# A change to a kernel

A Trainium2 kernel in raw Bass. Each change is traced through the code before it is run; then its result is given, and at the end why.

## The inputs

From the reference program:

~~~python
kernel_name = 'mk_gnn_preln_d2_gnn_r64_59b6d0'
~~~

The reference program's inputs, by name, type and shape:

~~~text
x: float32 [100000, 64]
src: int32 [50000]
dst: int32 [50000]
edge_attr_32: float32 [50000, 32]
L0_gnn_u: float32 [16, 1]
L0_gnn_W1: float32 [97, 128]
L0_gnn_b1: float32 [128]
L0_gnn_W2: float32 [128, 64]
L0_gnn_b2: float32 [64]
L1_gnn_W: float32 [64, 64]
L1_gnn_b: float32 [64]
~~~

## The kernel

This version passes the check below. Parts that the changes do not touch are left out, as marked.

~~~python
from contextlib import ExitStack
import concourse.bass as bass
from concourse import mybir
F32 = mybir.dt.float32
I32 = mybir.dt.int32
U32 = mybir.dt.uint32
U8 = mybir.dt.uint8
BF16 = mybir.dt.bfloat16
F16 = mybir.dt.float16
ALU = mybir.AluOpType
ACT = mybir.ActivationFunctionType
AX = mybir.AxisListType
P = 128
N = 100000
E = 50000
FE = 32
D = 64
HID = 128
EPS = 1e-5
COLS = 512
POS = P * COLS
BT = 4
BLK = BT * P
BLOCKS = -(-E // BLK)
PAIRS = BLOCKS // 2
STEP = 1024
UNIT = 128
PER = 8
WP = 112
CONST = (126, 127)
AHEAD = 1
REC = 66
KEY = 64
ROW = 4 * REC
GROUPS = 800
SPAN = 12
LAST = BLOCKS * PER
PAD = GROUPS * UNIT
DUMMY = STEP
ROWS = BLOCKS * STEP + DUMMY
HALF_E = E // 2
LOW = 15
SPLIT = 507 * P
LOW_TOP = SPLIT + 255
HIGH_ADD = 2 ** 16 + 256 - SPLIT
BIG = 3.4028e38
XRING = 8
HRING = 2
LEAD = 4
SP_LOADS = (6, 4)
RRING = 4
WRING = 4
ORING = 3
TAIL = 12
SRC_REC, SRC_WIN, SRC_HOT, SRC_EXP, SRC_ADD, SRC_PUT = 1, 3, 5, 6, 7, 9
DST_TAKE, DST_CONV, DST_REC, DST_WIN, DST_HOT, DST_EXP, DST_ADD, DST_PUT = 1, 2, 3, 6, 8, 9, 10, 12
KEY_AT, RSTD_AT = 416, 448
assert BLOCKS % 2 == 0 and N <= BLOCKS * STEP and PAD % STEP == 0
assert HALF_E < 2 ** LOW and LOW_TOP < 255 * 256 and PAD + HIGH_ADD < 2 ** 17
assert BT * REC <= DUMMY // P * D
assert HRING * STEP <= SPAN * GROUPS // 2
def valid(n):
    return 0 <= n < BLOCKS
def build(nc, x, src, dst, edge_attr, u, W1, b1, W2, b2, W, b, src_keys, dst_keys, src_cols, dst_cols, dst_lines, out):
    T = nc.dram_tensor("node_table", [ROWS, D], F32).ap()
    rows_src = nc.dram_tensor("rows_src", [3, POS], F32).ap()
    rows_dst = nc.dram_tensor("rows_dst", [1, POS], F32).ap()
    recs = [nc.dram_tensor(f"records{s}", [(BLOCKS + 1) * BLK, REC], F32).ap() for s in range(2)]
    with ExitStack() as ctx:
        def sb(name, shape, dt=F32):
            return ctx.enter_context(nc.sbuf_tensor(name, shape, dt))
        def ps(name, shape):
            return ctx.enter_context(nc.psum_tensor(name, shape, F32))
        def sem(name):
            return ctx.enter_context(nc.semaphore(name))
        def several(name, k):
            return [sem(f"{name}_{b_}") for b_ in range(k)]
        def two(name):
            return several(name, 2)
        ident = sb("ident", [P, P])
        one = sb("one", [P, P])
        pos_i = sb("pos_i", [P, COLS], I32)
        pos_f = sb("pos_f", [P, COLS])
        next_pos = sb("next_pos", [P, COLS])
        low_i = sb("low_i", [P, COLS], I32)
        dummy_f = sb("dummy_f", [P, COLS])
        prow_i = sb("prow_i", [P, P], I32)
        flip = sb("flip", [P, 7, P])
        psign_i = sb("psign_i", [P, 1], I32)
        psign = sb("psign", [P, 1])
        eps_t = sb("eps_t", [P, 1])
        shifted = sb("shifted", [P, P + 2])
        node_of_i = sb("node_of_i", [P, STEP], I32)
        node_of = sb("node_of", [P, STEP])
        base_i = sb("base_i", [P, GROUPS], I32)
        group_of = sb("group_of", [P, GROUPS], F16)
        span_f = sb("span_f", [P, SPAN])
        limit_i = sb("limit_i", [1, GROUPS], I32)
        limit = sb("limit", [1, GROUPS])
        pad_rec = sb("pad_rec", [P, DUMMY // P * D])
        w1_s = sb("w1_s", [96, HID])
        w1u = sb("w1u", [P, 1])
        b1_s = sb("b1_s", [P, 1])
        u_s = sb("u_s", [P, 1])
        w2_s = sb("w2_s", [P, D])
        b2_bc = sb("b2_bc", [P, D])
        w_s = sb("w_s", [D, 2 * D])
        b_bc = sb("b_bc", [P, D])
        wb_s = sb("wb_s", [D + 1, D])
        wd = sb("wd", [P, 2, D])
        bias_z = sb("bias_z", [P, 1])
        r0 = sb("r0", [P, P])
        c_neg = sb("c_neg", [P, D])
        added_rows = sb("added_rows", [P, D])
        part_f = sb("part_f", [P, D])
        c_bc = sb("c_bc", [P, D])
        relub = sb("relub", [P, D])
        node_i = sb("node_i", [P, COLS], I32)
        srcs_i = sb("srcs_i", [P, COLS], I32)
        ka = sb("ka", [P, COLS])
        kb = sb("kb", [P, COLS])
# ... lines 122 to 186 left out
        hn = [sb(f"hn{b_}", [P, BT, D]) for b_ in range(2)]
        agg = [sb(f"agg{b_}", [P, 2 * P]) for b_ in range(2)]
        whole = sb("whole", [P, BT, D])
        gagg = sb("gagg", [D + 1, BLK])
        p_g = [ps(f"p_g{b_}", [P, BLK]) for b_ in range(2)]
        p_z = [ps(f"p_z{b_}", [P, BLK]) for b_ in range(2)]
        p_m = [ps(f"p_m{b_}", [P, BLK]) for b_ in range(2)]
        p_t = ps("p_t", [P, COLS])
        p_u = ps("p_u", [P, COLS])
        p_e = [[p_t, p_u], [p_t, p_u, p_z[1]]]
        p_d = [[p_m[0]], [p_m[0], p_z[0]]]
        p_s = [(p_t, p_u), p_m]
        s_w = sem("weights_loaded")
        s_const = sem("constants_made")
        s_pool = sem("pool_step")
        s_v = sem("vector_step")
        s_src = sem("src_loaded")
        s_dstl = sem("dst_loaded")
        s_dplane = sem("dst_planes")
        s_dcols = sem("dst_columns")
        s_drows = sem("dst_source_rows")
        s_bound = sem("bounds_made")
        s_signs = sem("signs_summed")
        s_above = sem("above_made")
        s_near = sem("dst_starts_read")
        s_numbers = sem("numbers_counted")
        s_cast = sem("numbers_cast")
        s_dcast = sem("dst_nodes_cast")
        s_steps = sem("steps_above_dst")
        s_hot0 = sem("src_onehots_preset")
        s_base = sem("starts_summed")
        s_wrong = sem("wrong_counted")
        s_over = sem("groups_checked")
        s_wsum = sem("wrong_summed")
        s_fast = sem("choice_made")
        table_ok = sem("table_ok")
        s_tail = sem("tail_filled")
        s_tt = two("to_turn")
        s_pt = two("pe_turned")
        s_pw = sem("pe_weights")
        s_flip = sem("flips_counted")
        s_keys = sem("keys_made")
        s_gi = sem("gather_indices_ready")
        s_col = sem("sorted_columns_copied")
        s_row = sem("rows_ready")
        s_rw = sem("rows_written")
        s_wts = sem("weights_ready")
        pool_blocks = sem("pool_blocks")
        pe_blocks = sem("pe_blocks")
        sp_steps = sem("sp_steps")
        s_r0 = sem("r0_ready")
        s_preset = sem("windows_preset")
        s_preset1 = sem("dst_onehots_preset")
        s_start = sem("src_starts_ready")
        gathered = several("gathered", XRING)
        rows_in = two("rows_in")
        scaled, turned, scanned, feats_ok = sem("scaled"), sem("turned"), sem("scanned"), sem("feats_ok")
        z_ok, hid_ok, m_ok = sem("z_ok"), sem("hid_ok"), sem("m_ok")
        copied, keyed = sem("records_copied"), sem("keys_copied")
        keys_up = sem("window_keys_in_psum")
        rec_out = several("rec_out", RRING)
        win_in = several("win_in", WRING)
        hot_ok, expanded, added = sem("hot_ok"), sem("expanded"), sem("added")
        d_in = [two(f"dense_in{s}") for s in range(2)]
        d_out = [several(f"dense_out{s}", ORING) for s in range(2)]
        tail_in, tail_out = sem("tail_rows_in"), sem("tail_rows_out")
        stat_ok, var_ok, sd_ok, rstd_ok = sem("stat_ok"), sem("var_ok"), sem("sd_ok"), sem("rstd_ok")
        h_ok, ht_ok, hts_ok = sem("h_ok"), sem("ht_ok"), sem("hts_ok")
        g_dense_in, g_dense_ok, g_dense_out = two("g_dense_in"), two("g_dense_ok"), two("g_dense_out")
        g_row_in, g_row_ok, g_sent = two("g_row_in"), two("g_row_ok"), two("g_sent")
        g_pad, g_dst_in, g_rows_stored = sem("g_pad"), sem("g_dst_in"), sem("g_rows_stored")
        g_edge, g_source, g_x = sem("g_edge"), sem("g_source"), sem("g_x")
        g_bits, g_high, g_row = sem("g_bits"), sem("g_high"), sem("g_row")
        g_stat, g_var, g_sd, g_rstd = sem("g_stat"), sem("g_var"), sem("g_sd"), sem("g_rstd")
        g_norm, g_h, g_ht, g_c = sem("g_norm"), sem("g_h"), sem("g_ht"), sem("g_c")
        g_agg, g_carry, g_y, g_rec, g_stored = sem("g_agg"), sem("g_carry"), sem("g_y"), sem("g_rec"), sem("g_stored")
        turn_from, moves = [], 9 * 10 // 2
        for k in range(10, 17):
            turn_from.append(moves % 2)
            moves += 1 + (k - 9)
            turn_from.append(moves % 2)
            moves += 9
        key_tiles = [kb, ka]
        sorted_in, spare = key_tiles[moves % 2], key_tiles[1 - moves % 2]
        block = ctx.enter_context(nc.Block())
        def as_row(c):
            return c.rearrange("(a n) -> a n", a=1)
        def as_rows(c):
            return c.rearrange("(p j) -> p j", j=COLS)
        def win_count(k):
            return sum(16 * PER for j in range(k % WRING, k + 1, WRING))
        def delta(k):
            side, n = divmod(k, BLOCKS)
            return p_d[side][n % len(p_d[side])][:, 0:BT * D].rearrange("p (t d) -> p t d", d=D)
        tail_rows = [ka, kb, ha, hb, tm, td, nodef, gidx_f, dn_f, ds_f, ends, sign_out]
        assert len(tail_rows) == TAIL and TAIL % 2 == 0
        ringed = (PAIRS, PAIRS - TAIL // 2)
        def tail_of(m):
            return tail_rows[m - (BLOCKS - TAIL)][:, :]
        def tail_block(table, m):
            return table[STEP * m:STEP * (m + 1), :].rearrange("(p s) d -> p (s d)", p=P)
        def rows_of(table, k):
            return table[STEP * 2 * k:STEP * (2 * k + 2), :].rearrange("(b p t) d -> p b (t d)", b=2, p=P)
        def looped_rows(table, m):
            return table[bass.ds(STEP * m, STEP), :].rearrange("(q p t) d -> p q (t d)", p=P, t=2)
        def buf_rows(tile, b_=0):
            return tile[:, b_, :].rearrange("p (q r) -> p q r", q=4)
        rec_bytes = [recs[s].rearrange("e r -> (e r)").bitcast(U8) for s in range(2)]
        def window_rows(side, at):
            return rec_bytes[side][bass.ds(at, WP * ROW)].rearrange("(p b) -> p b", b=ROW)
        def rec_rows(side, n):
            return recs[side][BLK * n:BLK * (n + 1), :].rearrange("(p t) r -> p (t r)", t=BT)
        @block.sync
        def _(sp):
            sp.dma_start(node_i[:, :], src_keys).then_inc(s_src, 16)
            sp.dma_start(dn_i[:, :], dst_lines).then_inc(s_dstl, 16)
            for to, of in ((0, 0), (1, 2), (2, 1)):
                sp.dma_start(w1_s[FE * to:FE * (to + 1), :], W1[FE * of:FE * (of + 1), :]).then_inc(s_w, 16)
            sp.dma_start(w1u[:, :], W1[96, :].rearrange("(p a) -> p a", a=1)).then_inc(s_w, 16)
            sp.dma_start(b1_s[:, :], b1.rearrange("(p a) -> p a", a=1)).then_inc(s_w, 16)
            sp.dma_start(u_s[:, :], u[0:1, 0].partition_broadcast(P)).then_inc(s_w, 16)
            sp.dma_start(w2_s[:, :], W2).then_inc(s_w, 16)
            sp.dma_start(b2_bc[:, :], b2.partition_broadcast(P)).then_inc(s_w, 16)
            sp.dma_start(w_s[:, 0:D], W).then_inc(s_w, 16)
            sp.dma_start(w_s[:, D:2 * D], W).then_inc(s_w, 16)
            sp.dma_start(b_bc[:, :], b.partition_broadcast(P)).then_inc(s_w, 16)
            sp.dma_start(wb_s[D:D + 1, :], as_row(b)).then_inc(s_w, 16)
            full = E // COLS
            sp.dma_start(dcol_i[:, :], dst_cols).then_inc(s_dstl, 16)
            sp.dma_start(gi[1][:, :], src_cols).then_inc(s_dcols, 16)
            sp.dma_start(pair[0:full - 1, :], as_rows(dst[COLS - 1:COLS - 1 + (full - 1) * COLS])[:, 0:2]).then_inc(s_dstl, 16)
            sp.dma_start(pair[full - 1:full, :], as_row(dst[full * COLS - 1:full * COLS + 1])).then_inc(s_dstl, 16)
            sp.wait_ge(s_const, 1)
            for s in range(2):
                sp.dma_start(recs[s][BLOCKS * BLK:, :].rearrange("(p t) r -> p (t r)", t=BT), pad_rec[:, 0:BT * REC]).then_inc(s_tail, 16)
            for t in (T, out):
                sp.dma_start(t[BLOCKS * STEP:ROWS, :].rearrange("(p c) d -> p (c d)", p=P), pad_rec[:, :]).then_inc(s_tail, 16)
            def store_row(r, tile, nth):
                sp.wait_ge(s_row, nth)
                sp.dma_start(as_rows(rows_src[r]), tile[:, :]).then_inc(s_rw, 16)
            store_row(0, tm, 1)
            store_row(2, td, 2)
            store_row(1, hb, 3)
            sp.wait_ge(s_rw, 48)
            def windows(side, m):
                g = BLOCKS * side + m
                starts = start_row[side][0:1, PER * m:PER * m + SP_LOADS[side]]
                _, at = nc.values_load_multi_w_load_instructions(starts, engines=[mybir.EngineType.SP], min_val=0, max_val=E * ROW,
                                                                 skip_runtime_bounds_check_because="each start is a count of rows, lowered to its limit on the chip")
                for n in range(AHEAD + 1) if m == 0 else [min(m + AHEAD, BLOCKS - 1)]:
                    stored = BLOCKS * side + n
                    sp.wait_ge(rec_out[stored % RRING], 16 * (stored // RRING + 1))
                if side == 1 or m == BLOCKS - 1:
                    sp.wait_ge(expanded, g - WRING + 1)
                for q in range(SP_LOADS[side]):
                    sp.dma_start(win[g % WRING][0:WP, q, :].bitcast(U8), window_rows(side, at[q])).then_inc(win_in[g % WRING], 16)
            def load_dense(side, k, table):
                if k >= 2 or side == 1:
                    sp.wait_ge(added, BLOCKS * side + max(2 * k - 2, 0))
                sp.dma_start(din[k % 2][:, :, :], rows_of(table, k)).then_inc(d_in[side][k % 2], 16)
            def store_block(m, table):
                sp.wait_ge(added, m + 1)
                sp.dma_start(rows_of(table, m // 2)[:, m % 2, :], dout[m // 2 % ORING][:, m % 2, :]).then_inc(d_out[0][m // 2 % ORING], 16)
            def store_dense(side, k, table):
                sp.wait_ge(added, BLOCKS * side + 2 * k + 2)
                sp.dma_start(rows_of(table, k), dout[k % ORING][:, :, :]).then_inc(d_out[side][k % ORING], 16)
            for k in range(2):
                for r in range(3):
                    sp.dma_start(c_rows[k][FE * r:FE * (r + 1), :], rows_src[r, 2 * BLK * k:2 * BLK * (k + 1)].partition_broadcast(FE)).then_inc(rows_in[k], 16)
            for n in range(BLOCKS + SRC_PUT + 2):
                if n == SRC_WIN:
                    sp.wait_ge(s_preset, WRING)
                    sp.wait_ge(s_tail, 64)
                    sp.wait_ge(s_start, 1)
                if (n - SRC_HOT) % 2 == 0 and valid(n - SRC_HOT):
                    load_dense(0, (n - SRC_HOT) // 2, x)
                if valid(n - SRC_WIN):
                    windows(0, n - SRC_WIN)
                if (n - SRC_PUT) % 2 == 0 and valid(n - SRC_PUT) and n - SRC_PUT < BLOCKS - 2:
                    store_dense(0, (n - SRC_PUT) // 2, T)
            for m in (BLOCKS - 2, BLOCKS - 1):
                store_block(m, T)
            for b_ in range(ORING):
                sp.wait_ge(d_out[0][b_], 16 * ((PAIRS - 1 - b_) // ORING + 1 + (b_ == (PAIRS - 1) % ORING)))
            sp.sem_inc(table_ok, 1)
            sp.wait_ge(s_fast, 1)
            with sp.If(sp.value_load(fast[0:1, 0:1], min_val=0, max_val=1)):
                sp.wait_ge(s_drows, 1)
                for m in range(BLOCKS - TAIL, BLOCKS):
                    sp.dma_start(tail_of(m), tail_block(T, m)).then_inc(tail_in, 16)
                def store_tail(m):
                    sp.wait_ge(added, BLOCKS + m + 1)
                    sp.dma_start(tail_block(out, m), tail_of(m)).then_inc(tail_out, 16)
                for n in range(BLOCKS + DST_PUT + 2):
                    if valid(n - DST_WIN):
                        windows(1, n - DST_WIN)
                    if (n - DST_HOT) % 2 == 0 and valid(n - DST_HOT) and (n - DST_HOT) // 2 < ringed[1]:
                        load_dense(1, (n - DST_HOT) // 2, T)
                    if (n - DST_PUT) % 2 == 0 and valid(n - DST_PUT) and (n - DST_PUT) // 2 < ringed[1]:
                        store_dense(1, (n - DST_PUT) // 2, out)
                    if BLOCKS - TAIL <= n - DST_PUT - 1 < BLOCKS:
                        store_tail(n - DST_PUT - 1)
                for b_ in range(ORING):
                    sp.wait_ge(d_out[1][b_], 16 * ((ringed[1] - 1 - b_) // ORING + 1))
                sp.wait_ge(tail_out, 16 * TAIL)
            with sp.Else():
                def dense(side, table, to):
                    def step(n):
                        sp.dma_start(buf_rows(din[0]), looped_rows(table, n)).then_inc(g_dense_in[side], 16)
                        sp.wait_ge(g_dense_ok[side], n + 1)
                        sp.dma_start(looped_rows(to, n), buf_rows(dout[0])).then_inc(g_dense_out[side], 16)
                        sp.wait_ge(g_dense_out[side], 16 * (n + 1))
                        sp.sem_inc(sp_steps, 1)
                    with nc.sync.Fori(0, BLOCKS - 1) as n:
                        step(n)
                    step(BLOCKS - 1)
                def load_records(side):
                    with nc.sync.Fori(0, BLOCKS) as n:
                        sp.dma_start(rec[0][:, :, 0:D], recs[side][bass.ds(BLK * n, BLK), 0:D].rearrange("(p t) d -> p t d", t=BT)).then_inc(g_row_in[side], 16)
                        sp.wait_ge(g_sent[side], 16 * BT * (n + 1))
                        sp.sem_inc(sp_steps, 1)
                for slot in range(RRING):
                    sp.wait_ge(rec_out[slot], 16 * ((BLOCKS - 1 - slot) // RRING + 1))
                dense(0, x, T)
                load_records(0)
                sp.wait_ge(g_pad, 1)
                sp.dma_start(node_i[:, :], dst_keys).then_inc(g_dst_in, 16)
                sp.wait_ge(s_row, 4)
                sp.dma_start(as_rows(rows_dst[0]), tm[:, :]).then_inc(g_rows_stored, 16)
                sp.wait_ge(g_rows_stored, 16)
                dense(1, T, out)
                with nc.sync.Fori(0, BLOCKS) as n:
                    sp.dma_start(c_rows[0][0:D, 0:BLK], rows_dst[0, bass.ds(BLK * n, BLK)].partition_broadcast(D)).then_inc(g_c, 16)
                    sp.wait_ge(g_rec, n + 1)
                    sp.dma_start(recs[1][bass.ds(BLK * n, BLK), 0:D].rearrange("(p t) d -> p t d", t=BT), whole[:, :, :]).then_inc(g_stored, 16)
                    sp.wait_ge(g_stored, 16 * (n + 1))
                    sp.sem_inc(sp_steps, 1)
                load_records(1)
        @block.gpsimd
        def _(pool):
            g = nc.gpsimd
            step = [0]
            def link(ins):
                step[0] += 1
                ins.then_inc(s_pool, 1)
                pool.wait_ge(s_pool, step[0])
            link(g.iota(pos_i[:, :], [[1, COLS]], base=0, channel_multiplier=COLS))
            link(g.iota(psign_i[:, :], [[1, 1]], base=0, channel_multiplier=1))
            link(g.iota(prow_i[:, :], [[1, P]], base=0, channel_multiplier=0))
            for m in range(7):
                g.iota(flip[:, m, :].bitcast(I32), [[2 ** (6 - m), P]], base=64, channel_multiplier=0).then_inc(s_flip, 1)
            pool.wait_ge(s_flip, 7)
            g.iota(base_i[:, :], [[1, GROUPS]], base=0, channel_multiplier=0).then_inc(s_numbers, 1)
            pool.wait_ge(s_numbers, 1)
            g.iota(limit_i[:, :], [[BLK, GROUPS // PER], [0, PER]], base=(AHEAD + 1) * BLK - 2 * WP, channel_multiplier=0).then_inc(s_numbers, 1)
            pool.wait_ge(s_numbers, 2)
            g.iota(node_of_i[:, :], [[1, STEP]], base=0, channel_multiplier=0).then_inc(s_numbers, 1)
            pool.wait_ge(s_numbers, 3)
            pool.wait_ge(s_keys, 1)
            link(g.tensor_scalar(span_f[:, :], prow_i[:, 0:SPAN], 0.5, None, ALU.add))
            link(g.memset(eps_t[:, :], EPS))
            link(g.memset(one[:, :], 1.0))
            link(g.memset(wrong[:, :], 0.0))
            link(g.memset(pad_rec[:, :], -1.0))
            link(g.memset(gagg[D:D + 1, :], 1.0))
            link(g.memset(wd[:, :, :], 0.0))
            for t in rec:
                link(g.memset(t[:, :, :], 0.0))
            link(g.memset(ident[:, :], 0.0))
            link(g.memset(less[:, 0:1], 0.0))
            g.affine_select(out=ident[:, :], in_=ident[:, :], compare_op=ALU.not_equal, fill=1.0, base=0,
                                 pattern=[[-1, P]], channel_multiplier=1).then_inc(s_const, 1)
            pool.wait_ge(s_const, 1)
            link(g.memset(shifted[:, :], 0.0))
            link(g.affine_select(out=shifted[:, :], in_=shifted[:, :], compare_op=ALU.not_equal, fill=1.0, base=1,
                                 pattern=[[-1, P + 2]], channel_multiplier=1))
            pool.wait_ge(s_bound, 1)
            pool.wait_ge(s_signs, SPAN)
            link(g.tensor_scalar(less[:, 1:SPAN + 1], signs[:, :], 0.5, COLS / 2, ALU.mult, ALU.add))
            link(g.tensor_tensor(in_group[:, :], less[:, 1:SPAN + 1], less[:, 0:SPAN], ALU.subtract))
            pool.wait_ge(s_steps, 2 * SPAN)
            pool.sem_inc(s_above, 1)
            def gather_attr(n):
                for t in range(BT):
                    if t == 0 and n >= XRING:
                        pool.wait_ge(turned, n - XRING + 1)
                    g.indirect_dma_start(
                        out=xa[n % XRING][:, t, 0:FE], out_offset=None, in_=edge_attr,
                        in_offset=bass.IndirectOffsetOnAxis(ap=gi[0][:, BT * n + t:BT * n + t + 1], axis=0)).then_inc(gathered[n % XRING], 16)
            def gather_x(n):
                k = BLOCKS + n
                behind = n - LEAD
                if n < XRING:
                    pool.wait_ge(turned, k - XRING + 1)
                for t in range(BT):
                    if t == 0 and valid(behind):
                        pool.wait_ge(var_ok, behind + 1)
                    elif t == 1 and valid(behind - DST_HOT):
                        pool.wait_ge(hot_ok, BLOCKS + behind - DST_HOT + 1)
                    elif t == 2 and valid(behind):
                        pool.wait_ge(h_ok, behind + 1)
                    elif t == 3 and valid(behind - DST_ADD):
                        pool.wait_ge(added, BLOCKS + behind - DST_ADD + 1)
                    g.indirect_dma_start(
                        out=xa[k % XRING][:, t, :], out_offset=None, in_=T,
                        in_offset=bass.IndirectOffsetOnAxis(ap=gi[1][:, BT * n + t:BT * n + t + 1], axis=0)).then_inc(gathered[k % XRING], 16)
            pool.wait_ge(s_gi, 1)
            for n in range(BLOCKS):
                gather_attr(n)
            for b_ in range(XRING):
                pool.wait_ge(gathered[b_], 16 * BT * len(range(b_, BLOCKS, XRING)))
            pool.wait_ge(s_base, 2)
            for r, t in enumerate(hot1):
                g.tensor_copy(t[96:P, :, :], ident[96:P, CONST[1]:CONST[1] + 1].unsqueeze(2).to_broadcast([P - 96, PER, UNIT])).then_inc(s_preset1, 1)
                pool.wait_ge(s_preset1, r + 1)
            pool.wait_ge(s_near, 2)
            pool.wait_ge(s_cast, 2)
            for side, (row, more) in enumerate(((start_f, over), (near_f, over2))):
                link(g.tensor_scalar(room[:, :], row[:, :], float(-ROW), None, ALU.mult))
                link(g.tensor_tensor(room[:, :], room[:, :], limit[:, :], ALU.add))
                link(g.tensor_scalar(more[:, :], room[:, :], 0.0, None, ALU.is_lt))
                if side == 1:
                    link(g.tensor_scalar(room[:, :], room[:, :], 0.0, None, ALU.max))
                    link(g.tensor_tensor(room[:, :], limit[:, :], room[:, :], ALU.subtract))
                    link(g.tensor_copy(start_row[1][:, :], room[:, :]))
                link(g.tensor_tensor(room[:, 0:LAST], row[:, 1:LAST + 1], row[:, 0:LAST], ALU.subtract))
                link(g.tensor_scalar(room[:, 0:LAST], room[:, 0:LAST], float(WP), None, ALU.is_gt))
                last = g.tensor_tensor(more[:, 0:LAST], more[:, 0:LAST], room[:, 0:LAST], ALU.add)
                if side == 0:
                    link(last)
            last.then_inc(s_over, 1)
            pool.wait_ge(s_fast, 1)
            with pool.If(pool.value_load(fast[0:1, 0:1], min_val=0, max_val=1)):
                pool.wait_ge(s_drows, 1)
                pool.wait_ge(table_ok, 1)
                for n in range(BLOCKS):
                    gather_x(n)
            with pool.Else():
                def scatter(side, table):
                    with g.Fori(0, BLOCKS) as n:
                        pool.wait_ge(g_row_ok[side], n + 1)
                        pool.sem_inc(pool_blocks, 1)
                        for t in range(BT):
                            g.indirect_dma_start(
                                out=table, out_offset=bass.IndirectOffsetOnAxis(ap=stage_i[:, t:t + 1], axis=0),
                                in_=whole[:, t, :], in_offset=None, compute_op=ALU.add).then_inc(g_sent[side], 16)
                    pool.wait_ge(g_sent[side], 16 * BT * BLOCKS)
                scatter(0, T)
                with g.Fori(0, BLOCKS) as n:
                    pool.wait_ge(g_edge, n + 1)
                    pool.sem_inc(pool_blocks, 1)
                    for t in range(BT):
                        g.indirect_dma_start(
                            out=source_i[:, t:t + 1], out_offset=None, in_=src.rearrange("(e a) -> e a", a=1),
                            in_offset=bass.IndirectOffsetOnAxis(ap=stage_i[:, t:t + 1], axis=0)).then_inc(g_source, 16)
                    pool.wait_ge(g_row, n + 1)
                    pool.sem_inc(pool_blocks, 1)
                    for t in range(BT):
                        g.indirect_dma_start(
                            out=xa[0][:, t, :], out_offset=None, in_=T,
                            in_offset=bass.IndirectOffsetOnAxis(ap=source_i[:, t:t + 1], axis=0)).then_inc(g_x, 16)
                scatter(1, out)
        @block.scalar
        def _(act):
            s = nc.scalar
            def count_below(plane):
                for k in range(SPAN):
                    last = s.activation(sign_out[:, :], plane[:, :], ACT.Sign, bias=bound[:, k:k + 1], scale=-1.0,
                                        accum_out=signs[:, k:k + 1])
                    last.then_inc(s_signs, 1)
                    signs_n[0] += 1
                    if k < SPAN - 1:
                        act.wait_ge(s_signs, signs_n[0])
            signs_n = [0]
            act.wait_ge(s_numbers, 3)
            s.copy(group_of[:, :], base_i[:, :]).then_inc(s_cast, 1)
            act.wait_ge(s_dstl, 64)
            s.copy(dn_f[:, :], dn_i[:, :]).then_inc(s_dcast, 1)
            s.copy(rn[1][:, :], dcol_i[:, :]).then_inc(s_dplane, 1)
            act.wait_ge(s_dcast, 1)
            act.wait_ge(s_bound, 1)
            count_below(dn_f)
            act.wait_ge(s_cast, 1)
            for k in range(SPAN):
                s.activation(above[:, k, :], group_of[:, :], ACT.Sign, bias=bound_u[:, k:k + 1], scale=-1.0).then_inc(s_steps, 1)
            act.wait_ge(s_steps, SPAN)
            for k in range(SPAN):
                s.activation(above[:, k, :], above[:, k, :], ACT.Relu, scale=-1.0).then_inc(s_steps, 1)
            s.activation(limit[:, :], limit_i[:, :], ACT.Copy, scale=float(ROW))
            s.copy(node_of[:, :], node_of_i[:, :]).then_inc(s_cast, 1)
            act.wait_ge(s_cast, 2)
            act.wait_ge(s_base, 1)
            for h, row in enumerate(p_s[1]):
                last = s.copy(near_f[:, 400 * h:400 * (h + 1)], row[0:1, 0:400])
            last.then_inc(s_near, 1)
            act.wait_ge(s_wts, 1)
            for t in hot0:
                last = s.copy(t[96:P, :, :], ident[96:P, CONST[0]:CONST[0] + 1].unsqueeze(2).to_broadcast([P - 96, PER, UNIT]))
            last.then_inc(s_hot0, 1)
            act.wait_ge(s_hot0, 1)
            for r, t in enumerate(win):
                s.copy(t[96:P, :, 0:D], added_rows[96:P, :].unsqueeze(1).to_broadcast([P - 96, PER, D])).then_inc(s_preset, 1)
                act.wait_ge(s_preset, r + 1)
            def upper_windows(side, m):
# ... lines 591 to 594 left out
                for n in range(AHEAD + 1) if m == 0 else [min(m + AHEAD, BLOCKS - 1)]:
                    stored = BLOCKS * side + n
                    act.wait_ge(rec_out[stored % RRING], 16 * (stored // RRING + 1))
                if side == 1 and m < WRING or m >= BLOCKS - DST_WIN:
                    act.wait_ge(expanded, g - WRING + 1)
                for q in range(PER - SP_LOADS[side]):
                    s.dma_start(win[g % WRING][0:WP, SP_LOADS[side] + q, :].bitcast(U8), window_rows(side, at[q])).then_inc(win_in[g % WRING], 16)
            def load_rows(k):
                act.wait_ge(feats_ok, 2 * k - 2)
                for r in range(3):
                    s.dma_start(c_rows[k % 2][FE * r:FE * (r + 1), :], rows_src[r, 2 * BLK * k:2 * BLK * (k + 1)].partition_broadcast(FE)).then_inc(rows_in[k % 2], 16)
            def hidden(n):
                act.wait_ge(z_ok, n + 1)
                s.activation(hid[n % 2][:, :].rearrange("p (t n) -> p n t", n=P), p_z[n % 2][:, :].rearrange("p (n t) -> p n t", t=BT),
                             ACT.Relu, bias=bias_z[:, :]).then_inc(hid_ok, 1)
# ... lines 610 to 617 left out
            def store_rec(side, n):
                k = BLOCKS * side + n
                if side == 0:
                    act.wait_ge(keyed, k + 1)
                act.wait_ge(copied, k + 1)
                s.dma_start(rec_rows(side, n), rec[k % RRING][:, :, :].rearrange("p t r -> p (t r)")).then_inc(rec_out[k % RRING], 16)
            def from_columns(to, of):
                return s.copy(to[:, :].rearrange("c (n t) -> c t n", t=BT), of[:, :].rearrange("c (t n) -> c t n", n=P))
# ... lines 626 to 635 left out
            for n in range(BLOCKS + SRC_WIN):
                if valid(n - 1):
                    hidden(n - 1)
                if n % 2 == 0 and n >= 2 and valid(n + 2):
                    load_rows((n + 2) // 2)
                if n == 3:
# ... lines 642 to 653 left out
            def deviation(n):
                act.wait_ge(var_ok, n + 1)
                s.activation(sd[n % 2][:, :], mv[n % 2][:, :, 1], ACT.Sqrt, bias=eps_t[:, :]).then_inc(sd_ok, 1)
            def take_turned(n):
                act.wait_ge(ht_ok, n + 1)
                s.activation(agg[n % 2][:, :], p_g[n % 2][:, 0:2 * P], ACT.Relu).then_inc(hts_ok, 1)
# ... lines 660 to 685 left out
        def _(dve):
            step = [0]
            v = nc.vector
            def link(ins):
                step[0] += 1
                ins.then_inc(s_v, 1)
                dve.wait_ge(s_v, step[0])
# ... lines 693 to 700 left out
            def halves_first():
                link(v.tensor_scalar(half_a[:, :].rearrange("p (q n) -> p q n", n=P), flip[:, 6:7, :].to_broadcast([P, BT, P]), -0.5, 0.5, ALU.mult, ALU.add))
            def row_of_empty():
                dve.wait_ge(s_w, 192)
                link(v.scalar_tensor_tensor(bias_z[:, :], w1u[:, :], u_s[:, 0:1], b1_s[:, :], ALU.mult, ALU.add))
                v.tensor_scalar(r0[:, :], bias_z[:, :].to_broadcast([P, P]), 0.0, None, ALU.max).then_inc(s_r0, 1)
                v.tensor_scalar(relub[:, :], b_bc[:, :], 0.0, None, ALU.max)
            def weights_turned():
                dve.wait_ge(s_pw, 1)
                v.tensor_scalar(c_neg[:, :], p_g[0][:, 0:D], -1.0, None, ALU.mult)
                v.tensor_copy(wb_s[0:D, :], p_g[1][0:D, 0:D])
                for h in range(2):
                    v.tensor_copy(wd[D * h:D * (h + 1), h, :], p_g[1][D * h:D * (h + 1), 0:D])
                link(v.tensor_tensor(c_bc[:, :], p_g[0][:, 0:D], b2_bc[:, :], ALU.add))
            def positions():
                v.tensor_copy(pos_f[:, :], pos_i[:, :])
                link(v.tensor_scalar(srcs_i[:, :], pos_i[:, :], DUMMY - 1, None, ALU.bitwise_and))
                link(v.tensor_scalar(dummy_f[:, :], srcs_i[:, :], float(BLOCKS * STEP), None, ALU.add))
                link(v.tensor_scalar(next_pos[:, :], pos_f[:, :], 1.0, None, ALU.add))
            def constant_rows():
                link(v.tensor_scalar(part_f[:, :], c_bc[:, :], ident[:, CONST[0]:CONST[0] + 1], None, ALU.mult))
                link(v.scalar_tensor_tensor(added_rows[:, :], b_bc[:, :], ident[:, CONST[1]:CONST[1] + 1], part_f[:, :], ALU.mult, ALU.add))
                v.tensor_copy(rowmax[:, :], eps_t[:, :]).then_inc(s_wts, 1)
            def bounds(first_node_i):
                link(v.tensor_scalar(low_node_i[:, 0:1], first_node_i, 7, None, ALU.logical_shift_right))
                link(v.tensor_copy(low_node[:, :], low_node_i[:, 0:1]))
                link(v.tensor_scalar(bound_u[:, :], span_f[:, :], low_node[:, 0:1], None, ALU.add))
                v.tensor_scalar(bound[:, :], bound_u[:, :], float(UNIT), UNIT / 2 - 0.5, ALU.mult, ALU.add).then_inc(s_bound, 1)
            def rows_above():
                for k in range(SPAN):
                    v.tensor_scalar(above[:, k, :], group_of[:, :], bound_u[:, k:k + 1], None, ALU.is_gt)
                dve.wait_ge(s_signs, SPAN * 2)
                link(v.tensor_scalar(less[:, 1:SPAN + 1], signs[:, :], 0.5, COLS / 2, ALU.mult, ALU.add))
                v.tensor_tensor(in_group[:, :], less[:, 1:SPAN + 1], less[:, 0:SPAN], ALU.subtract).then_inc(s_above, 1)
            def group_starts():
                dve.wait_ge(s_near, 2)
                v.scalar_tensor_tensor(start_row[0][:, :], start_f[:, :], float(ROW), limit[:, :], ALU.mult, ALU.min).then_inc(s_start, 1)
                v.tensor_scalar(wrong[0:1, 4:5], start_f[:, LAST:LAST + 1], float(E), None, ALU.not_equal)
                v.tensor_scalar(wrong[0:1, 5:6], near_f[:, LAST:LAST + 1], float(E), None, ALU.not_equal)
            def choice():
                dve.wait_ge(s_over, 3)
                v.reduce_sum(wrong1[:, :], wrong[:, :], AX.X).then_inc(s_wrong, 1)
                dve.wait_ge(s_wsum, 1)
                v.tensor_scalar(fast[:, :], p_m[1][0:1, 0:1], 0.0, None, ALU.is_equal).then_inc(s_fast, 1)
# ... lines 745 to 767 left out
            def permute(tile, up, down):
                v.tensor_scalar(tm[:, :].bitcast(I32), tile[:, :], 2 ** down - 1, up, ALU.bitwise_and, ALU.logical_shift_left)
                link(v.tensor_scalar(td[:, :].bitcast(I32), tile[:, :], down, 2 ** up - 1, ALU.logical_shift_right, ALU.bitwise_and))
                link(v.scalar_tensor_tensor(tile[:, :], tile[:, :], -1024, tm[:, :].bitcast(I32), ALU.bitwise_and, ALU.bitwise_or))
                link(v.tensor_tensor(tile[:, :], tile[:, :], td[:, :].bitcast(I32), ALU.bitwise_or))
            def encode():
                v.tensor_scalar(td[:, :], node_i[:, :], 2.0, float(HIGH_ADD - LOW_TOP), ALU.mult, ALU.add)
                link(v.tensor_scalar(ka[:, :], node_i[:, :], -1.0, float(LOW_TOP), ALU.mult, ALU.add))
                link(v.scalar_tensor_tensor(tm[:, :], node_i[:, :], float(SPLIT), td[:, :], ALU.is_ge, ALU.mult))
                link(v.tensor_tensor(kb[:, :].bitcast(I32), ka[:, :], tm[:, :], ALU.add))
                link(v.scalar_tensor_tensor(ka[:, :].bitcast(I32), kb[:, :].bitcast(I32), LOW, low_i[:, :], ALU.logical_shift_left, ALU.bitwise_or))
                link(v.tensor_scalar(kb[:, :], ka[:, :], psign[:, :], None, ALU.mult))
            def pairs(tile, d):
                w = tile[:, :].rearrange("p (n t d) -> p n t d", t=2, d=d)
                return w[:, :, 0, :], w[:, :, 1, :]
            def mirror(tile, m):
                w = tile[:, :].rearrange("p (n m) -> p n m", m=m)
                return w[:, :, 0:m // 2], w[:, :, m // 2:m][:, :, ::-1]
            def sort(to_turn, turned_by, beside=lambda t: None):
# ... lines 787 to 790 left out
                def finish(ins, last):
                    if last:
                        ins.then_inc(to_turn, 1)
                    else:
                        link(ins)
                def exchange(view, arg, of=None, last=False):
                    lo, hi = view(keys[0] if of is None else of, arg)
                    to_lo, to_hi = view(keys[1], arg)
                    if of is not None:
                        link(v.tensor_copy(to_hi, hi))
                        hi = to_hi
# ... lines 802 to 804 left out
                def exchange_halves(d, of=None, half_of=None, last=False, turned_next=False):
# ... lines 806 to 808 left out
                    to_hlo, to_hhi = pairs(hb if turned_next else half[1], d)
                    if of is not None:
                        v.tensor_copy(to_hi, hi)
                        link(v.tensor_copy(to_hhi, hhi))
# ... lines 813 to 822 left out
                    low_half = v.tensor_tensor(to_hlo, hhi, first, ALU.add)
                    if of is not None:
                        link(low_half)
                    finish(v.tensor_tensor(to_hhi, hlo, first, ALU.subtract), last)
                    keys.reverse()
                    half.reverse()
                for k in range(1, 10):
                    exchange(mirror, 2 ** k)
                    for q in range(k - 2, -1, -1):
                        exchange(pairs, 2 ** q, last=(k == 9 and q == 0))
                for k in range(10, 17):
                    assert keys[0] is key_tiles[turn_from[2 * (k - 10)]]
# ... lines 835 to 848 left out
                    for q in range(8, -1, -1):
# ... lines 850 to 852 left out
                        else:
                            exchange_halves(2 ** q, of=of, half_of=p_u if q == 8 else None)
                assert keys[0] is sorted_in and half[0] is half_a
            def to_columns(tile, turned_):
                return v.tensor_copy(tile[:, :].rearrange("c (n t) -> c t n", t=BT),
                                     turned_[:, :].rearrange("c (t n) -> c t n", n=P))
# ... lines 859 to 916 left out
            def scale_attr(n):
                dve.wait_ge(gathered[n % XRING], 16 * BT * (n // XRING + 1))
                v.tensor_tensor(xa[n % XRING][:, :, FE:2 * FE], xa[n % XRING][:, :, 0:FE],
                                share[:, BT * n:BT * (n + 1)].unsqueeze(2).to_broadcast([P, BT, FE]), ALU.mult).then_inc(scaled, 1)
# ... lines 921 to 932 left out
            def key_at(k):
                return p_m[1][0:WP, KEY_AT + PER * (k % 2):KEY_AT + PER * (k % 2 + 1)]
            def keys_to_psum(side, m):
                k = BLOCKS * side + m
                dve.wait_ge(win_in[k % WRING], win_count(k))
                v.tensor_copy(key_at(k), win[k % WRING][0:WP, :, KEY]).then_inc(keys_up, 1)
            def onehots(side, m):
                k = BLOCKS * side + m
                if side == 1 and m < HRING:
                    dve.wait_ge(s_preset1, HRING)
                elif side == 1:
# ... lines 944 to 948 left out
            def add_dense(side, m):
                k, pair_, b_ = BLOCKS * side + m, m // 2, m % 2
                dve.wait_ge(expanded, k + 1)
                if pair_ >= ringed[side]:
                    if m == 2 * ringed[side]:
                        dve.wait_ge(tail_in, 16 * TAIL)
                    v.scalar_tensor_tensor(tail_of(m), p_e[side][m % len(p_e[side])][:, :], 0.0, tail_of(m),
                                           ALU.max, ALU.add).then_inc(added, 1)
                    return
                if b_ == 0:
# ... lines 959 to 964 left out
                else:
                    ins = v.scalar_tensor_tensor(dout[pair_ % ORING][:, b_, :], to[:, :], 0.0, din[pair_ % 2][:, b_, :], ALU.max, ALU.add)
                ins.then_inc(added, 1)
            def less_constant(n):
                dve.wait_ge(m_ok, n + 1)
                v.tensor_tensor(rec[n % RRING][:, :, 0:D], delta(n), c_neg[:, :].unsqueeze(1).to_broadcast([P, BT, D]), ALU.add).then_inc(copied, 1)
# ... lines 971 to 1033 left out
                def dense(side, row):
                    def step(n):
                        dve.wait_ge(g_dense_in[side], 16 * (n + 1))
                        v.tensor_tensor(dout[0][:, 0, :].rearrange("p (q d) -> p q d", d=D),
                                        din[0][:, 0, :].rearrange("p (q d) -> p q d", d=D),
                                        row[:, :].unsqueeze(1).to_broadcast([P, 2 * BT, D]), ALU.add).then_inc(g_dense_ok[side], 1)
                        dve.wait_ge(g_dense_out[side], 16 * (n + 1))
                        v.tensor_copy(rowmax[:, :], eps_t[:, :])
                    with v.Fori(0, BLOCKS - 1) as n:
                        step(n)
                    step(BLOCKS - 1)
                def stage_rows(side):
                    with v.Fori(0, BLOCKS) as n:
                        dve.wait_ge(g_row_in[side], 16 * (n + 1))
                        v.tensor_copy(whole[:, :, :], rec[0][:, :, 0:D])
                        v.tensor_copy(stage_i[:, :], sx[:, bass.ds(BT * n, BT)]).then_inc(g_row_ok[side], 1)
                        dve.wait_ge(g_sent[side], 16 * BT * (n + 1))
                        v.tensor_copy(rowmax[:, :], eps_t[:, :])
# ... lines 1052 to 1104 left out
        def _(pe):
# ... lines 1106 to 1108 left out
            def turn(to, of):
                for q in range(BT):
                    last = tr(to[:, q * P:(q + 1) * P], of[:, q * P:(q + 1) * P], ident[:, :])
                return last
            def turn_columns(to, of):
                for t in range(BT):
                    last = tr(to[:, t * P:(t + 1) * P], of[:, t::BT], ident[:, :])
                return last
            def sum_starts(side, nth):
                pe.wait_ge(s_above, nth)
                for h, row in enumerate(p_s[side]):
                    for k in range(SPAN):
                        last = mm(row[0:1, 0:400], in_group[:, k:k + 1], above[:, k, 400 * h:400 * (h + 1)],
                                  start=k == 0, stop=k == SPAN - 1)
                last.then_inc(s_base, 1)
# ... lines 1124 to 1131 left out
            def between_turns(t):
                if t == 7:
                    sum_starts(1, 1)
                elif t == 5:
                    pe.wait_ge(s_r0, 1)
                    mm(p_g[0][:, 0:D], r0[:, :], w2_s[:, :], start=True, stop=True)
                    tr(p_g[1][:, 0:D], w_s[:, :], ident[0:D, 0:D]).then_inc(s_pw, 1)
            def index_turns(side):
                pe.wait_ge(s_tt[side], 15)
                turn_columns(p_t, gidx_f).then_inc(s_pt[side], 1)
                pe.wait_ge(s_tt[side], 16)
                mm(p_u[:, 258:259], shifted[:, 0:P], side_out[:, 0:1], start=True, stop=True)
                mm(p_u[:, 259:260], shifted[:, 2:P + 2], side_out[:, 1:2], start=True, stop=True).then_inc(s_pt[side], 1)
# ... lines 1145 to 1151 left out
            turn_columns(p_u, ha).then_inc(s_pt[0], 1)
            pe.wait_ge(s_tt[0], 20)
            pe.wait_ge(s_gi, 1)
            turn_columns(p_t, sorted_in)
            turn_columns(p_g[1], spare).then_inc(s_pt[0], 1)
            pe.wait_ge(s_wts, 1)
            def turn_attr(n):
                if n == 1:
                    pe.wait_ge(s_col, 2)
                pe.wait_ge(scaled, n + 1)
                for t in range(BT):
                    last = tr(p_g[n % 2][0:2 * FE, t::BT], xa[n % XRING][:, t, :], ident[:, :])
                last.then_inc(turned, 1)
            def layer1(n):
                pe.wait_ge(feats_ok, n + 1)
                mm(p_z[n % 2][:, :], w1_s[:, :], feats[n % 2][:, :], start=True, stop=True).then_inc(z_ok, 1)
            def layer2(n):
                pe.wait_ge(hid_ok, n + 1)
                if n >= 1:
                    pe.wait_ge(copied, n)
                for t in range(BT):
                    last = mm(p_m[0][:, D * t:D * (t + 1)], hid[n % 2][:, P * t:P * (t + 1)], w2_s[:, :], start=True, stop=True)
                last.then_inc(m_ok, 1)
            def expand(side, m):
                k = BLOCKS * side + m
                ring = p_e[side]
                to = ring[m % len(ring)]
                if side == 1 or m >= 2:
                    pe.wait_ge(added, max(k - len(ring) + 1, BLOCKS * side))
                stream(to, BLK)
                pe.wait_ge(hot_ok, k + 1)
                for s in range(PER):
                    last = mm(to[:, D * s:D * (s + 1)], hots[side][m % HRING][:, s, :], win[k % WRING][:, s, 0:D], start=True, stop=True)
                last.then_inc(expanded, 1)
            def stream(bank, width):
                mm(bank[:, 0:width], one[:, :], one[:, :].unsqueeze(1).to_broadcast([P, width // P, P]), start=True, stop=True)
            turn_attr(0)
            for n in range(BLOCKS + SRC_EXP):
                if valid(n + 1):
                    turn_attr(n + 1)
                if n == 2:
                    sum_starts(0, 2)
                if valid(n - SRC_EXP):
                    expand(0, n - SRC_EXP)
                if valid(n - 1):
                    layer2(n - 1)
                if valid(n):
                    layer1(n)
            pe.wait_ge(s_wrong, 1)
            mm(p_m[1][0:1, 0:1], wrong1[:, 0:1], one[:, 0:1], start=True, stop=True).then_inc(s_wsum, 1)
            pe.wait_ge(s_fast, 1)
            with pe.If(pe.value_load(fast[0:1, 0:1], min_val=0, max_val=1)):
                def turn_h(n):
                    pe.wait_ge(h_ok, n + 1)
                    for h in range(2):
                        last = tr(p_g[n % 2][:, P * h:P * (h + 1)], hn[n % 2][:, 2 * h:2 * h + 2, :].rearrange("p t d -> p (t d)"), ident[:, :])
                    last.then_inc(ht_ok, 1)
                def conv(n):
                    k = BLOCKS + n
                    pe.wait_ge(hts_ok, n + 1)
                    pe.wait_ge(copied, max(k - 1, BLOCKS))
                    for h in range(2):
                        last = mm(p_d[1][n % 2][:, P * h:P * (h + 1)], agg[n % 2][:, P * h:P * (h + 1)], wd[:, :, :].rearrange("p t d -> p (t d)"),
                                  start=True, stop=True)
                    last.then_inc(m_ok, 1)
                for n in range(BLOCKS + DST_EXP):
                    if valid(n - DST_EXP):
                        expand(1, n - DST_EXP)
                    if valid(n - DST_EXP) and valid(n - DST_EXP + 1):
                        pe.wait_ge(added, max(BLOCKS + n - DST_EXP + 1 - len(p_e[1]) + 1, BLOCKS))
                        stream(p_e[1][(n - DST_EXP + 1) % len(p_e[1])], BLK // 2)
                    if valid(n - DST_CONV):
                        conv(n - DST_CONV)
                    if valid(n):
                        turn_h(n)
            with pe.Else():
                sort_turns(s_tt[1], s_pt[1], lambda t: None)
                index_turns(1)
                pe.wait_ge(s_tt[1], 17)
                turn_columns(p_t, sorted_in)
                turn_columns(p_u, spare).then_inc(s_pt[1], 1)
                with nc.tensor.Fori(0, BLOCKS) as n:
                    pe.wait_ge(g_h, n + 1)
                    pe.sem_inc(pe_blocks, 1)
                    for t in range(BT):
                        last = tr(p_g[0][0:D, t::BT], hn[0][:, t, :], ident[:, :])
                    last.then_inc(g_ht, 1)
                    pe.wait_ge(g_agg, n + 1)
                    for t in range(BT):
                        last = mm(p_m[0][:, D * t:D * (t + 1)], gagg[0:D + 1, t::BT], wb_s[:, :], start=True, stop=True)
                    last.then_inc(g_y, 1)
_INS = ['x', 'src', 'dst', 'edge_attr_32', 'L0_gnn_u', 'L0_gnn_W1', 'L0_gnn_b1', 'L0_gnn_W2', 'L0_gnn_b2',
        'L1_gnn_W', 'L1_gnn_b']
def kernel(**inputs):
    import numpy as _np
    import concourse.bacc as _bacc
    from concourse import mybir as _mybir
    from concourse.bass_utils import run_bass_kernel_spmd as _run
    laid = {name: _np.ascontiguousarray(inputs[name]) for name in _INS}
    padded = _np.zeros((BLOCKS * STEP, D), _np.float32)
    padded[:N] = laid['x']
    laid['x'] = _np.ascontiguousarray(padded.reshape(BLOCKS, PER, P, D).transpose(0, 2, 1, 3)).reshape(BLOCKS * STEP, D)
    def halves(a):
        t = _np.full((2, POS // 2), PAD, _np.int32)
        t[:, :HALF_E] = a.reshape(2, HALF_E)
        return t.reshape(P, COLS)
    def lines(a, fill):
        t = _np.full(POS, fill, _np.int32)
        t[:E] = a
        return t.reshape(P, COLS)
    def columns(a, fill):
        return _np.ascontiguousarray(lines(a, fill).reshape(P, P, BT).transpose(1, 0, 2)).reshape(P, COLS)
    laid['src_keys'], laid['dst_keys'] = halves(laid['src']), halves(laid['dst'])
    laid['src_cols'], laid['dst_cols'] = columns(laid['src'], 0), columns(laid['dst'], PAD)
    laid['dst_lines'] = lines(laid['dst'], PAD)
    nc = _bacc.Bacc("TRN2", target_bir_lowering=False, num_devices=1)
    arrays, args = {}, []
    for name, a in laid.items():
        arrays[f"in_{name}_dram"] = a
        args.append(nc.dram_tensor(f"in_{name}_dram", a.shape, _mybir.dt.from_np(a.dtype), kind="ExternalInput").ap())
    args.append(nc.dram_tensor("out_dram", (ROWS, D), _mybir.dt.float32, kind="ExternalOutput").ap())
    build(nc, *args)
    r = _run(nc, [arrays], core_ids=[0])
    rows = r.results[0]["out_dram"][:BLOCKS * STEP].reshape(BLOCKS, P, PER, D)
    return rows.transpose(0, 2, 1, 3).reshape(BLOCKS * STEP, D)[:N]
~~~

## The check

Each version is built for the chip and then run in the instruction-level simulator with its race detector on. The run must end, and the outputs must be finite and agree with the reference within bounds. A version can fail by a data race, a semaphore race, a deadlock, NaN or inf, wrong values, a read of memory that it has not written, or a refusal by the build. The simulator fills memory that was never written with NaN and refuses most reads of bytes that still belong to an earlier tile.

## Change 1, to the kernel above

~~~diff
--- before.py
+++ after.py
@@ -52,6 +52,7 @@
 WRING = 4
 ORING = 3
 TAIL = 12
+LAST_PUT = 4
 SRC_REC, SRC_WIN, SRC_HOT, SRC_EXP, SRC_ADD, SRC_PUT = 1, 3, 5, 6, 7, 9
 DST_TAKE, DST_CONV, DST_REC, DST_WIN, DST_HOT, DST_EXP, DST_ADD, DST_PUT = 1, 2, 3, 6, 8, 9, 10, 12
 KEY_AT, RSTD_AT = 416, 448
@@ -384,7 +385,7 @@
                         load_dense(1, (n - DST_HOT) // 2, T)
                     if (n - DST_PUT) % 2 == 0 and valid(n - DST_PUT) and (n - DST_PUT) // 2 < ringed[1]:
                         store_dense(1, (n - DST_PUT) // 2, out)
-                    if BLOCKS - TAIL <= n - DST_PUT - 1 < BLOCKS:
+                    if BLOCKS - LAST_PUT <= n - DST_PUT - 1 < BLOCKS:
                         store_tail(n - DST_PUT - 1)
                 for b_ in range(ORING):
                     sp.wait_ge(d_out[1][b_], 16 * ((ringed[1] - 1 - b_) // ORING + 1))
@@ -521,6 +522,9 @@
                 pool.wait_ge(table_ok, 1)
                 for n in range(BLOCKS):
                     gather_x(n)
+                for m in range(BLOCKS - TAIL, BLOCKS - LAST_PUT):
+                    pool.wait_ge(added, BLOCKS + m + 1)
+                    g.dma_start(tail_block(out, m), tail_of(m)).then_inc(tail_out, 16)
             with pool.Else():
                 def scatter(side, table):
                     with g.Fori(0, BLOCKS) as n:
@@ -1215,12 +1219,14 @@
                                   start=True, stop=True)
                     last.then_inc(m_ok, 1)
                 for n in range(BLOCKS + DST_EXP):
+                    if not valid(n) and valid(n - DST_CONV):
+                        conv(n - DST_CONV)
                     if valid(n - DST_EXP):
                         expand(1, n - DST_EXP)
-                    if valid(n - DST_EXP) and valid(n - DST_EXP + 1):
+                    if valid(n - DST_EXP) and valid(n):
                         pe.wait_ge(added, max(BLOCKS + n - DST_EXP + 1 - len(p_e[1]) + 1, BLOCKS))
                         stream(p_e[1][(n - DST_EXP + 1) % len(p_e[1])], BLK // 2)
-                    if valid(n - DST_CONV):
+                    if valid(n) and valid(n - DST_CONV):
                         conv(n - DST_CONV)
                     if valid(n):
                         turn_h(n)
~~~

### Trace

1. Hunks in order.
 - A new constant `LAST_PUT = 4`.
 - SP's tail stores narrow from `BLOCKS - TAIL` to `BLOCKS - LAST_PUT` (`tail_of`, `out`, `tail_out`).
 - Pool gains a loop after `gather_x` that waits on `added` and issues `g.dma_start(tail_block(out, m), tail_of(m))`, incrementing `tail_out`.
 - In PE's fast branch, `conv` moves ahead of `expand` once `n` is no longer valid, and the extra `stream` stops there (`p_d[1]`, `p_e[1]`, `m_ok`, `expanded`).

2. Constants. BLOCKS = ceil(50000/512) = 98, PAIRS = 49, `ringed[1]` = 43, so ring pairs cover blocks 0 to 85 and the tail is 86 to 97. Pool stores 86..93 (8 blocks) and SP stores 94..97 (4). Each block is stored exactly once. SP's last is m = 97 at n = 110, inside range(112).

3. Does `sp.wait_ge(tail_out, 16 * TAIL)` still mean completion? The increments are 8*16 + 4*16 = 192, and the wait is for 192, the full sum. No partial value is waited on, so mixing the two issuers cannot satisfy it early. The Trainium skill's DMA page warns about two DMAs in flight sharing a semaphore with an intermediate wait; none exists here. SP therefore outlasts Pool's stores.

4. Are Pool's source bytes ready? `add_dense` for m >= 86 writes `tail_of(m)` and increments `added`. For m = 86 Pool waits for 185 = 98+86+1; for m = 90, 189; for m = 93, 192. Side 0 contributes 98. These are the thresholds `store_tail` used. No printed fast-branch line writes `ka`, `kb` and the others after their add.

5. Operands. `tail_block(out, m)` is [128, 8*64 = 512], and `tail_of(m)` is [128, 512] in SBUF. A plain SBUF to DRAM copy from Pool is legal, with no PSUM. Its `out` rows 1024m..1024m+1023 are disjoint from SP's blocks and from the rows at 100352 and above. `tail_of` and `tail_block` are defined in `build` before the blocks.

6. Can Pool's new waits hang? They follow `gather_x(97)`, whose t = 3 wait is `added` >= 98+83+1 = 182. After that no fast-branch consumer needs Pool for gathers. The adds need windows, one-hots and `expand`, none of which waits on `tail_out`.

7. PE trips, n in 0..106.
 - n = 50: expand(41), stream for block 42, conv(48), turn_h(50), as before.
 - n = 97: expand(88), stream for 89, conv(95), turn_h(97), as before.
 - n = 98: conv(96), expand(89).
 - n = 99: conv(97), expand(90).
 - n = 100..106: expand(91..97).
 All 98 convs and expands remain, and `m_ok` still ends at 196.

8. Does an early conv overwrite a bank still being read? conv(96) writes `p_m[0]` and waits for `copied` >= 193, so record 94, the previous user of that bank, is copied. conv(97) writes `p_z[0]` after 194, record 95. `p_e[1]` is `p_t, p_u, p_z[1]`: other banks. The keys sit in `p_m[1]`.

9. Does the early conv form a cycle? conv(96) needs `hts_ok` 97, from turn_h(96), already issued at n = 96. ACT's explicit window wait begins at m = 92 = 98-6, for `expanded` >= 98+92-3 = 187, met by expand(88) at PE trip 97. SP's window 92 needs the same. The next threshold, 188 for window 93, needs expand(89) after conv(96). take_turned(97) needs only turn_h(97) and sits one offset behind the block index, so ACT reaches it around window 92. No cycle appears in the printed lines.

10. Which waits go with the removed streams? At n = 98 the removed wait was `added` >= 98+98-10 = 186, before writing the bank of block 90. expand(90) itself waits for k-2 = 98+90-2 = 186. At n = 105 the removed 193 equals expand(97)'s own. `expand` starts with `stream(to, BLK)` and every later matmul has `start=True`, so no value or written bit depended on the lost stream.

11. Did anyone infer expansion from `m_ok`? Formerly `m_ok` for conv(96) implied expand(89) done; now it does not. `onehots(1, 91)` reuses slot 91%2 = 1, read by expand(89), near the same DVE trip as record 96; 92 pairs with expand(90) likewise. The printed head is an unconditional `elif side == 1:`, but its body and `record` are left out, so that wait is not visible. Later blocks 93..97 have no record beside them, so m_ok cannot order their slot reuse; an expansion wait is needed for those anyway. `add_dense` waits `expanded, k + 1` itself, and SP's side-1 windows wait explicitly.

12. ACT's windows for m < 92 may lean on PE order through `ht_ok`: window 91 needs expand(87), issued at trip 96 before turn_h(96). That trip is unaltered. Reuse of `agg` by take_turned(97) needs conv(95), still before turn_h(97).

13. Weighing. No printed line fails. The riskiest new access is Pool's read of `tail_of(m)`, closed by `pool.wait_ge(added, BLOCKS + m + 1)`. The residual risk is the one-hot slot reuse at blocks 91 and 92, which would show as a data race if only m_ok ordered it. The version is expected to pass.

Verdict before the run: it passes the check (chance of passing: 83 in 100).

### Result

The version failed with a semaphore race.

~~~text
SemaphoreRace: SP (I-3922) increments semaphore 186:tail_rows_out from 128 to 144 and is not ordered after Pool (I-21210)'s wait for it >= 128, which can be met by Pool (I-6997) (incremented it to 16), Pool (I-6999) (incremented it to 32), Pool (I-7001) (incremented it to 48), Pool (I-7003) (incremented it to 64), Pool (I-7005) (incremented it to 80), Pool (I-7007) (incremented it to 96), Pool (I-7009) (incremented it to 112), Pool (I-7011) (incremented it to 128) and also by Pool (I-6999) (incremented it to 32), Pool (I-7001) (incremented it to 48), Pool (I-7003) (incremented it to 64), Pool (I-7005) (incremented it to 80), Pool (I-7007) (incremented it to 96), Pool (I-7009) (incremented it to 112), Pool (I-7011) (incremented it to 128) and this update: on hardware the wait may pass after either.
~~~

## Trying a fix

The message sets SP's raise of `tail_rows_out` from 128 to 144 against a Pool wait for 128. No printed Pool line waits on `tail_out`, but that wait is likely one for Pool's own DMAs: the new loop issues eight, for m = 86 to 93, and 8 * 16 = 128. The change's `g.dma_start(...).then_inc(tail_out, 16)` put them on the semaphore that `store_tail` also raises. Seven Pool stores give 112, and one SP store makes 128, so the wait can pass with a Pool store in flight. SP's store is ordered neither after that wait nor after all eight increments. Step 3 weighed only SP's full sum of 192. One repair is to give Pool's stores a count that SP never raises, while SP still waits for all twelve stores.

~~~diff
--- before.py
+++ after.py
@@ -251,5 +251,5 @@
         d_in = [two(f"dense_in{s}") for s in range(2)]
         d_out = [several(f"dense_out{s}", ORING) for s in range(2)]
-        tail_in, tail_out = sem("tail_rows_in"), sem("tail_rows_out")
+        tail_in, tail_out, tail_put = sem("tail_rows_in"), sem("tail_rows_out"), sem("tail_rows_put")
         stat_ok, var_ok, sd_ok, rstd_ok = sem("stat_ok"), sem("var_ok"), sem("sd_ok"), sem("rstd_ok")
         h_ok, ht_ok, hts_ok = sem("h_ok"), sem("ht_ok"), sem("hts_ok")
@@ -390,5 +390,6 @@
                 for b_ in range(ORING):
                     sp.wait_ge(d_out[1][b_], 16 * ((ringed[1] - 1 - b_) // ORING + 1))
-                sp.wait_ge(tail_out, 16 * TAIL)
+                sp.wait_ge(tail_out, 16 * LAST_PUT)
+                sp.wait_ge(tail_put, 16 * (TAIL - LAST_PUT))
             with sp.Else():
                 def dense(side, table, to):
@@ -525,5 +526,5 @@
                 for m in range(BLOCKS - TAIL, BLOCKS - LAST_PUT):
                     pool.wait_ge(added, BLOCKS + m + 1)
-                    g.dma_start(tail_block(out, m), tail_of(m)).then_inc(tail_out, 16)
+                    g.dma_start(tail_block(out, m), tail_of(m)).then_inc(tail_put, 16)
             with pool.Else():
                 def scatter(side, table):
~~~

`tail_put` is raised by Pool alone, so a wait for 128 needs all eight Pool stores. SP's four raise `tail_out` to 64, and SP waits for both full sums. One more semaphore is needed: 86 precede `tail_out`, whose number is 186, so the last would be about 228, below 256. The remaining risk is a hidden race from the moved `conv` calls or one-hot slots, though the reported update already comes late, with the store of block 94. Chance of passing: 88 in 100.

The patched version passed the check.

The run confirms that separate counts end the semaphore race with the moved `conv` calls kept; it was not a run on a chip. The patch cures the fault: `tail_put` takes Pool's 128, `tail_out` takes SP's 64, and SP still waits for all twelve stores. It gives up no part of the change and adds no wait between the two engines' stores. Where Pool's wait comes from remains a guess. A second count was one repair.

## Why change 1 failed

An increment that a `>=` wait did not count, but that could stand in for one it counted, is safe only when ordered after the wait or after the increments it counted. Before the change SP alone raised `tail_out`, so the clash could not arise.

Harm on a chip was not run. SP still needs all 192, and no printed fast-branch Pool work follows the wait, so likely only the checker objects.

The trace in hindsight. Step 3 went wrong. It took `sp.wait_ge(tail_out, 16 * TAIL)` as the only wait on the semaphore and wrote "none exists here" of an intermediate wait. It checked the final sum, not whether Pool's end depended on a partial count. The printed code showed the shared counter, and that Pool's loop ends on DMAs with no Pool wait of its own; the wait for 128 is known only from the message. The step also cited the skill's shared-semaphore warning and dismissed it. Step 13 then ranked the `tail_of(m)` read and one-hot reuse as the risks and did not list this one.

Step 9 has a smaller slip: ACT's explicit window wait does not begin at m = 92, since `side == 1 and m < WRING` also waits for windows 0 to 3. The block, wait and bank counts in steps 2, 6, 7, 8 and 10 recount correctly. The one-hot doubt of step 11 concerns PE lines that the patched version keeps.

To carry over. When DMA stores are split between Pool and SP, give each engine's stores their own completion semaphore; a correct final sum in one engine does not clear a partial count that another may wait for.
